# Rescheduling of the mixture stage: second-layer norms, shared-expert units of batch 0 and the state scan of batch 1 across the engines

A Trainium2 kernel in raw Bass, reviewed for correctness before it was run.

## The reference

~~~python
import numpy as np
import jax
import jax.numpy as jnp
def _softmax(x, axis=-1):
    return jax.nn.softmax(x, axis=axis)
def _gelu(x):
    return jax.nn.gelu(x, approximate=True)
def _silu(x):
    return jax.nn.silu(x)
def _sigmoid(x):
    return jax.nn.sigmoid(x)
def _layernorm(x, axis=-1, eps=1e-05):
    m = jnp.mean(x, axis=axis, keepdims=True)
    v = jnp.var(x, axis=axis, keepdims=True)
    return (x - m) / jnp.sqrt(v + eps)
def _scatter_add(tgt, idx, src, axis=0):
    return tgt.at[idx].add(src)
def _segment_sum(src, seg, n):
    return jax.ops.segment_sum(src, seg, n)
kernel_name = 'mk_seq_postln_d2_jaxref_r8_0048f4'
def setup_inputs(seed: int=0):
    np.random.seed(seed)
    _w = jnp.asarray
    def _L0_attn_setup():
        import math
        import jax, jax.numpy as jnp
        import numpy as np
        B, S, D, H, DH = (2, 256, 128, 16, 64)
        INNER = H * DH
        def _l2norm(t):
            n = jnp.linalg.norm(t, axis=-1, keepdims=True)
            return t / jnp.maximum(n, 1e-12)
        key = jax.random.key(seed)
        k0, k1, k2, k3 = jax.random.split(key, 4)
        x = jax.random.normal(k0, (B, S, D), dtype=jnp.float32)
        w_q = jax.random.normal(k1, (D, INNER), dtype=jnp.float32) * 0.02
        w_kv = jax.random.normal(k2, (D, 2 * INNER), dtype=jnp.float32) * 0.02
        w_out = jax.random.normal(k3, (INNER, D), dtype=jnp.float32) * 0.02
        b_out = jnp.zeros((D,), dtype=jnp.float32)
        scale_init = -math.log(math.log2(S ** 2 - S))
        scale = jnp.full((1, H, 1, 1), scale_init, dtype=jnp.float32)
        return {'x': x, 'w_q': w_q, 'w_kv': w_kv, 'w_out': w_out, 'b_out': b_out, 'scale': scale}
    _L0_attn_in = _L0_attn_setup()
    def _L0_ffn_setup():
        import jax, jax.numpy as jnp
        import numpy as np
        B, S, H = (2, 256, 128)
        E, I, K = (8, 512, 2)
        def _moe_forward(x, gate_w, wg, wu, wd):
            b, s, h = x.shape
            x_flat = x.reshape(-1, h)
            logits = x_flat @ gate_w.T
            top_v, top_i = jax.lax.top_k(logits, K)
            probs = jax.nn.softmax(top_v.astype(jnp.float32), axis=-1).astype(logits.dtype)
            one_hot = jax.nn.one_hot(top_i, E, dtype=probs.dtype)
            combine = jnp.einsum('tk,tke->et', probs, one_hot)
            def body(acc, ws):
                wge, wue, wde, we = ws
                hidden = jax.nn.silu(x_flat @ wge.T) * (x_flat @ wue.T)
                return (acc + we[:, None] * (hidden @ wde.T), None)
            out, _ = jax.lax.scan(body, jnp.zeros_like(x_flat), (wg, wu, wd, combine))
            return out.reshape(b, s, h)
        key = jax.random.key(seed)
        ks = jax.random.split(key, 5)
        scale_h = 1.0 / np.sqrt(H)
        scale_i = 1.0 / np.sqrt(I)
        x = jax.random.normal(ks[0], (B, S, H), dtype=jnp.float32)
        gate_w = jax.random.normal(ks[1], (E, H), dtype=jnp.float32) * scale_h
        wg = jax.random.normal(ks[2], (E, I, H), dtype=jnp.float32) * scale_h
        wu = jax.random.normal(ks[3], (E, I, H), dtype=jnp.float32) * scale_h
        wd = jax.random.normal(ks[4], (E, H, I), dtype=jnp.float32) * scale_i
        return {'x': x, 'gate_w': gate_w, 'wg': wg, 'wu': wu, 'wd': wd}
    _L0_ffn_in = _L0_ffn_setup()
    def _L1_attn_setup():
        import jax, jax.numpy as jnp
        import numpy as np
        DT_MIN, DT_MAX = (0.001, 0.1)
        BSZ, SEQ, DM, DS = (8, 256, 128, 16)
        def _depthwise_conv(x, conv_w, conv_b):
            xc = jnp.transpose(x, (0, 2, 1))
            y = jax.lax.conv_general_dilated(xc, conv_w, window_strides=(1,), padding=[(1, 1)], feature_group_count=xc.shape[1], dimension_numbers=('NCH', 'OIH', 'NCH'))
            y = y + conv_b[None, :, None]
            return jnp.transpose(y, (0, 2, 1))
        key = jax.random.key(seed)
        ks = jax.random.split(key, 8)
        x = jax.random.normal(ks[0], (BSZ, SEQ, DM), jnp.float32)
        a_log = jax.random.normal(ks[1], (DM, DS), jnp.float32) * -0.5
        b = jax.random.normal(ks[2], (DM, DS), jnp.float32) * 0.02
        c = jax.random.normal(ks[3], (DM, DS), jnp.float32) * 0.02
        dt_w = jax.random.normal(ks[4], (DM, DM), jnp.float32) * (1.0 / np.sqrt(DM))
        dt_b = jnp.zeros((DM,), jnp.float32)
        conv_w = jax.random.normal(ks[5], (DM, 1, 3), jnp.float32) * (1.0 / np.sqrt(3.0))
        conv_b = jnp.zeros((DM,), jnp.float32)
        return {'x': x, 'a_log': a_log, 'b': b, 'c': c, 'dt_w': dt_w, 'dt_b': dt_b, 'conv_w': conv_w, 'conv_b': conv_b}
    _L1_attn_in = _L1_attn_setup()
    def _L1_ffn_setup():
        import jax, jax.numpy as jnp
        import numpy as np
        TOP_K = 2
        def _mlp(x, w_fc, w_proj):
            return jnp.square(jax.nn.relu(x @ w_fc.T)) @ w_proj.T
        key = jax.random.key(seed)
        ks = jax.random.split(key, 6)
        B, S, D, E = (4, 256, 128, 8)
        d_ff = 4 * D
        x = jax.random.normal(ks[0], (B, S, D), dtype=jnp.float32)
        router_w = jax.random.normal(ks[1], (E, D), dtype=jnp.float32) * 0.02
        w_fc = jax.random.normal(ks[2], (E, d_ff, D), dtype=jnp.float32) * 0.02
        w_proj = jax.random.normal(ks[3], (E, D, d_ff), dtype=jnp.float32) * 0.02
        shared_fc = jax.random.normal(ks[4], (d_ff, D), dtype=jnp.float32) * 0.02
        shared_proj = jax.random.normal(ks[5], (D, d_ff), dtype=jnp.float32) * 0.02
        return {'x': x, 'router_w': router_w, 'w_fc': w_fc, 'w_proj': w_proj, 'shared_fc': shared_fc, 'shared_proj': shared_proj}
    _L1_ffn_in = _L1_ffn_setup()
    _d = {'L0_attn_x': _L0_attn_in['x'], 'L0_attn_w_q': _L0_attn_in['w_q'], 'L0_attn_w_kv': _L0_attn_in['w_kv'], 'L0_attn_w_out': _L0_attn_in['w_out'], 'L0_attn_b_out': _L0_attn_in['b_out'], 'L0_attn_scale': _L0_attn_in['scale'], 'L0_ffn_gate_w': _L0_ffn_in['gate_w'], 'L0_ffn_wg': _L0_ffn_in['wg'], 'L0_ffn_wu': _L0_ffn_in['wu'], 'L0_ffn_wd': _L0_ffn_in['wd'], 'L1_attn_a_log': _L1_attn_in['a_log'], 'L1_attn_b': _L1_attn_in['b'], 'L1_attn_c': _L1_attn_in['c'], 'L1_attn_dt_w': _L1_attn_in['dt_w'], 'L1_attn_dt_b': _L1_attn_in['dt_b'], 'L1_attn_conv_w': _L1_attn_in['conv_w'], 'L1_attn_conv_b': _L1_attn_in['conv_b'], 'L1_ffn_router_w': _L1_ffn_in['router_w'], 'L1_ffn_w_fc': _L1_ffn_in['w_fc'], 'L1_ffn_w_proj': _L1_ffn_in['w_proj'], 'L1_ffn_shared_fc': _L1_ffn_in['shared_fc'], 'L1_ffn_shared_proj': _L1_ffn_in['shared_proj']}
    _x0 = _d['L0_attn_x']
    _d['L0_attn_x'] = jax.random.normal(jax.random.fold_in(jax.random.key(seed), 1), (2, 1024, 128), dtype=_x0.dtype)
    del _x0
    return _d
def reference(L0_attn_x, L0_attn_w_q, L0_attn_w_kv, L0_attn_w_out, L0_attn_b_out, L0_attn_scale, L0_ffn_gate_w, L0_ffn_wg, L0_ffn_wu, L0_ffn_wd, L1_attn_a_log, L1_attn_b, L1_attn_c, L1_attn_dt_w, L1_attn_dt_b, L1_attn_conv_w, L1_attn_conv_b, L1_ffn_router_w, L1_ffn_w_fc, L1_ffn_w_proj, L1_ffn_shared_fc, L1_ffn_shared_proj):
    def _L0_attn_ref(x, w_q, w_kv, w_out, b_out, scale):
        import math
        import jax, jax.numpy as jnp
        import numpy as np
        B, S, D, H, DH = (2, 256, 128, 16, 64)
        INNER = H * DH
        def _l2norm(t):
            n = jnp.linalg.norm(t, axis=-1, keepdims=True)
            return t / jnp.maximum(n, 1e-12)
        b, s, _ = x.shape
        h = scale.shape[1]
        q = (x @ w_q).reshape(b, s, h, -1).transpose(0, 2, 1, 3)
        kv = x @ w_kv
        k, v = jnp.split(kv, 2, axis=-1)
        k = k.reshape(b, s, h, -1).transpose(0, 2, 1, 3)
        v = v.reshape(b, s, h, -1).transpose(0, 2, 1, 3)
        q = _l2norm(q) * jnp.exp(scale)
        k = _l2norm(k)
        sim = jnp.einsum('bhid,bhjd->bhij', q, k)
        attn = jax.nn.softmax(sim, axis=-1)
        out = jnp.einsum('bhij,bhjd->bhid', attn, v)
        out = out.transpose(0, 2, 1, 3).reshape(b, s, h * out.shape[-1])
        return out @ w_out + b_out
    def _L0_ffn_ref(x, gate_w, wg, wu, wd):
        import jax, jax.numpy as jnp
        import numpy as np
        B, S, H = (2, 256, 128)
        E, I, K = (8, 512, 2)
        def _moe_forward(x, gate_w, wg, wu, wd):
            b, s, h = x.shape
            x_flat = x.reshape(-1, h)
            logits = x_flat @ gate_w.T
            top_v, top_i = jax.lax.top_k(logits, K)
            probs = jax.nn.softmax(top_v.astype(jnp.float32), axis=-1).astype(logits.dtype)
            one_hot = jax.nn.one_hot(top_i, E, dtype=probs.dtype)
            combine = jnp.einsum('tk,tke->et', probs, one_hot)
            def body(acc, ws):
                wge, wue, wde, we = ws
                hidden = jax.nn.silu(x_flat @ wge.T) * (x_flat @ wue.T)
                return (acc + we[:, None] * (hidden @ wde.T), None)
            out, _ = jax.lax.scan(body, jnp.zeros_like(x_flat), (wg, wu, wd, combine))
            return out.reshape(b, s, h)
        return _moe_forward(x, gate_w, wg, wu, wd)
    def _L1_attn_ref(x, a_log, b, c, dt_w, dt_b, conv_w, conv_b):
        import jax, jax.numpy as jnp
        import numpy as np
        DT_MIN, DT_MAX = (0.001, 0.1)
        BSZ, SEQ, DM, DS = (8, 256, 128, 16)
        def _depthwise_conv(x, conv_w, conv_b):
            xc = jnp.transpose(x, (0, 2, 1))
            y = jax.lax.conv_general_dilated(xc, conv_w, window_strides=(1,), padding=[(1, 1)], feature_group_count=xc.shape[1], dimension_numbers=('NCH', 'OIH', 'NCH'))
            y = y + conv_b[None, :, None]
            return jnp.transpose(y, (0, 2, 1))
        Bn, N, C = x.shape
        D = a_log.shape[1]
        xf = _depthwise_conv(x, conv_w, conv_b)
        dt = jax.nn.sigmoid(xf @ dt_w.T + dt_b) * (DT_MAX - DT_MIN) + DT_MIN
        A = -jax.nn.softplus(a_log)
        def step(s, inp):
            xt, dtt = inp
            expA = jnp.exp(dtt[..., None] * A)
            s = expA * s + (dtt * xt)[..., None] * b
            y = jnp.einsum('bcd,cd->bc', s, c)
            return (s, y)
        s0 = jnp.zeros((Bn, C, D), x.dtype)
        xs = (jnp.transpose(xf, (1, 0, 2)), jnp.transpose(dt, (1, 0, 2)))
        _, ys = jax.lax.scan(step, s0, xs)
        return jnp.transpose(ys, (1, 0, 2))
    def _L1_ffn_ref(x, router_w, w_fc, w_proj, shared_fc, shared_proj):
        import jax, jax.numpy as jnp
        import numpy as np
        TOP_K = 2
        def _mlp(x, w_fc, w_proj):
            return jnp.square(jax.nn.relu(x @ w_fc.T)) @ w_proj.T
        B, S, D = x.shape
        E = router_w.shape[0]
        T = B * S
        flat = x.reshape(T, D)
        logits = flat @ router_w.T
        probs = jax.nn.softmax(logits.astype(jnp.float32), axis=-1)
        topk_p, topk_i = jax.lax.top_k(probs, TOP_K)
        topk_w = (topk_p / jnp.maximum(topk_p.sum(-1, keepdims=True), 1e-09)).astype(flat.dtype)
        combine = jnp.zeros((T, E), dtype=flat.dtype)
        combine = combine.at[jnp.arange(T)[:, None], topk_i].add(topk_w)
        out = jnp.zeros_like(flat)
        for e in range(E):
            out = out + _mlp(flat, w_fc[e], w_proj[e]) * combine[:, e:e + 1]
        out = out + _mlp(flat, shared_fc, shared_proj)
        return out.reshape(B, S, D)
    x = L0_attn_x
    x = _layernorm(x + _L0_attn_ref(x, L0_attn_w_q, L0_attn_w_kv, L0_attn_w_out, L0_attn_b_out, L0_attn_scale), axis=-1)
    x = _layernorm(x + _L0_ffn_ref(x, L0_ffn_gate_w, L0_ffn_wg, L0_ffn_wu, L0_ffn_wd), axis=-1)
    x = _layernorm(x + _L1_attn_ref(x, L1_attn_a_log, L1_attn_b, L1_attn_c, L1_attn_dt_w, L1_attn_dt_b, L1_attn_conv_w, L1_attn_conv_b), axis=-1)
    x = _layernorm(x + _L1_ffn_ref(x, L1_ffn_router_w, L1_ffn_w_fc, L1_ffn_w_proj, L1_ffn_shared_fc, L1_ffn_shared_proj), axis=-1)
    return x
_drawn_inputs = setup_inputs
def setup_inputs(seed=0):
    import zlib
    import numpy as np
    out = dict(_drawn_inputs(seed))
    spreads = {'L0_attn_b_out': (0.0, 0.1),
     'L0_attn_scale': (-2.772235631942749, 0.6),
     'L1_attn_dt_b': (0.0, 0.8),
     'L1_attn_conv_b': (0.0, 0.8)}
    factors = {'L0_attn_w_q': 8.0,
     'L0_attn_w_out': 2.725,
     'L1_attn_a_log': 8.0,
     'L1_attn_b': 8.0,
     'L1_attn_c': 8.0,
     'L1_attn_dt_w': 8.0,
     'L1_attn_conv_w': 8.0,
     'L1_ffn_router_w': 3.235,
     'L1_ffn_w_fc': 3.11,
     'L1_ffn_w_proj': 2.85}
    for name, (base, spread) in spreads.items():
        noise = np.random.default_rng([zlib.crc32(name.encode()), seed]).standard_normal(out[name].shape)
        drawn = base * np.exp(spread * noise) if base else spread * noise
        out[name] = jnp.asarray(drawn.astype(out[name].dtype))
    for name, factor in factors.items():
        out[name] = (out[name] * factor).astype(out[name].dtype)
    return out
~~~

## The kernel before

This version passed the check below.

Parts that the change does not touch are left out, as marked.

~~~python
import concourse.bass as bass
from concourse import mybir
from contextlib import ExitStack
F32 = mybir.dt.float32
F16 = mybir.dt.float16
BF16 = mybir.dt.bfloat16
U32 = mybir.dt.uint32
ALU = mybir.AluOpType
ACT = mybir.ActivationFunctionType
AX = mybir.AxisListType.X
P = 128
B, S, D = 2, 1024, 128
T = B * S
NT = T // P
H, DH = 16, 64
QKV = 3 * DH
E = 8
FF = 512
NC = FF // P
DS = 16
EPS = 1e-5
def high(ap):
# ... lines 23 to 26 left out
SLOTS = 16
QW = 256
KT = 4
PB = 5
LAG = 3
PJ = 8
VW = 130
STK = 5 * DH
WCH = 4
TAIL = 32
RESIDUAL_AT = 14
GROUP_AT = (0, 3, 5, 7)
SUM_AT = (1, 4, 6, 8)
VALUE_AT = (1, 4, 9, 15)
VALUE_LOW_AT = (1, 4, 10, 15)
NORM_AT = (4, 6, 8, 10)
TURN_AT = (6, 8, 9, 10, 11, 12, 13, 14)
OUT_TURN_AT = (24, 28, 31, 32, 35, 36, 37, 41)
OUT_AT = (41, 44, 46, 50, 58, 60, 62, 63)
UP_HIGH_AT = (18, 26)
UP_LOW_AT = (20, 28)
# ... lines 48 to 66 left out
class Semaphores:
    def __init__(self, nc, tag):
        self.nc, self.tag, self.made = nc, tag, []
    def __call__(self, name):
        self.made.append(self.nc.alloc_semaphore(name=f"{name}_{self.tag}"))
# ... lines 72 to 75 left out
class Constants:
# ... lines 77 to 83 left out
    def sync(self, eng):
# ... lines 85 to 92 left out
        for b in range(B):
            eng.dma_start(t["xs"][b].rearrange("(j p) c -> p j c", p=P),
                          t["zero"][:, :].unsqueeze(1).to_broadcast([P, TILES, 2 * D])).then_inc(self.s_cleared, 16)
        eng.wait_ge(self.s_loaded, 16 * len(loads))
        eng.wait_ge(self.s_down, 16)
        eng.wait_ge(self.s_cleared, 16 * B)
# ... lines 99 to 132 left out
def attention(nc, io, t):
    es = ExitStack()
    sem = Semaphores(nc, "at")
    def sb(name, shape, dt):
        return es.enter_context(nc.sbuf_tensor(name, shape, dt))
    def ps(name, shape, dt):
        return es.enter_context(nc.psum_tensor(name, shape, dt))
    with es:
# ... lines 141 to 155 left out
        QK = sb("QK", [P, 2, 3, T], F16)
        V = sb("V", [P, 2, NT, VW], F16)
# ... lines 158 to 162 left out
        OT = sb("OT", [P, PJ, 2, P], F32)
# ... lines 164 to 169 left out
        SC = [ps(f"SC{i}", [P, KT, QW], F32) for i in range(2)]
        OP = [ps(f"OP{i}", [P, 512], F32) for i in range(2)]
# ... lines 172 to 217 left out
        def heads(eng, emit, constants=None):
# ... lines 219 to 223 left out
            for s in range(TAIL):
                emit(H // 2, s)
                if s == SLOTS // 2 and constants:
                    constants(eng)
        def projection_bank(h, j):
            return OP[0] if isinstance(h, int) and h == 0 and j % 2 else M0
        def chunk(c):
            return slice(c * H * QKV // WCH, (c + 1) * H * QKV // WCH)
        def out_bank(i, u):
            return SC[0][:, 0, :] if isinstance(i, int) and i == H // 2 - 1 and u % 2 else M0[:, 0:2 * P]
        def ended(i):
            return isinstance(i, int) and i == H // 2
        def prepares(i, s):
            return not (isinstance(i, int) and 2 * i + s // SLOTS >= H - 1)
        def started(i, back):
            return not (isinstance(i, int) and i - back < 0)
        def exists(i, back):
            return started(i, back) and not (ended(i) and not back)
        @block.sync
        def _(eng):
# ... lines 244 to 260 left out
        def _(eng):
# ... lines 262 to 265 left out
            def m1_free(h, j, i, s, here=0):
                wait(eng, s_turned_read_vector, 4 if h else (j + 1) // 2)
                wait(eng, s_turned_read_scalar, 8 * h - 4 + j if h else j // 2)
                wait(eng, s_out_turned_read, 8 * i + out_before(s + here, turn_slot))
            def proj(h, j):
# ... lines 271 to 306 left out
            def av(i, s):
# ... lines 308 to 317 left out
                for kt in range(KT):
                    tile = bat * 8 + kh * KT + kt
                    for r in range(2):
                        hi = high(Pr[:, n % PB, kt, P * r:P * r + P])[:, 1::2]
                        lo = Pl[:, n % PB, kt, P * r:P * r + P]
                        at = VW * r
                        first = kh == 0 and kt == 0 and r == 0
                        last = kh == 1 and kt == KT - 1 and r == 1
                        eng.matmul(OP[u % 2][:, at:at + 129], hi, V[:, b, tile, 0:129],
                                   start=first, stop=False, skip_group_check=True)
# ... lines 328 to 341 left out
            def slot(i, s):
                h, sh = 2 * i + s // SLOTS, s % SLOTS
                pj, tp = before(proj_slot, sh), before(tp_slot, sh)
                if not prepares(i, s):
                    pj, tp = (0, 0) if ended(i) or s >= SLOTS else (pj, tp)
                nh = H if not prepares(i, s) else h + 1
                if isinstance(i, int) and i == 0 and s == SLOTS:
                    eng.wait_ge(s_w_low, WCH)
                if not ended(i):
                    scores(i, s)
                if s >= LAG and not ended(i):
                    av(i, s - LAG)
                elif s < LAG and started(i, 1):
                    av(i - 1, s + 2 * SLOTS - LAG)
                if (x := out_unit(s, turn_slot)) and exists(i, x[0]):
                    m1_free(nh, tp, i, s)
                    out_transposes(i - x[0], x[1])
                if (x := out_unit(s, out_slot)) and exists(i, x[0]):
                    if ended(i):
                        wait(eng, s_exps, 2 * SLOTS * (H // 2))
                        wait(eng, s_out_added, 8 * i + out_before(s, out_slot) - 1)
                    else:
                        m0_free(nh, pj, i, s)
                    out_product(i - x[0], x[1])
# ... lines 366 to 385 left out
        def _(eng):
# ... lines 387 to 421 left out
            def slot(i, s):
                h, sh = 2 * i + s // SLOTS, s % SLOTS
                if isinstance(i, int) and i == 0 and s == TURN_AT[0]:
                    eng.wait_ge(s_w_low, WCH)
                if not ended(i):
                    exps(i, s)
                if (x := out_unit(s, turn_slot)) and exists(i, x[0]):
                    read_out_transposes(i - x[0], x[1])
                if prepares(i, s):
                    prepare(h + 1, (s // SLOTS + 1) % 2, sh)
                if s in UP_HIGH_AT and not ended(i):
                    high_up(i, UP_HIGH_AT.index(s))
            def high_up(i, c):
                wait(eng, s_up_loaded, 16 * i + 16)
# ... lines 436 to 462 left out
        def _(eng):
# ... lines 464 to 536 left out
            def slot(i, s):
                h, sh = 2 * i + s // SLOTS, s % SLOTS
                if not ended(i):
                    low_probs(i, s)
                if isinstance(i, int) and i == 0:
                    if s == RESIDUAL_AT:
                        start_residual()
                if (x := out_unit(s, out_slot)) and exists(i, x[0]):
                    if isinstance(i, int) and i < 2:
                        eng.wait_ge(s_residual, 1)
                    add_out(i - x[0], x[1])
                if prepares(i, s):
                    prepare(h + 1, (s // SLOTS + 1) % 2, sh)
                if s % 2 == 0:
                    if s >= 4 and not ended(i):
                        read_out(i, s - 4)
                    elif s < 4 and started(i, 1):
                        read_out(i - 1, s + 2 * SLOTS - 4)
                if s in UP_LOW_AT and not ended(i):
                    low_up(i, UP_LOW_AT.index(s))
            def low_up(i, c):
                wait(eng, s_up_high, 2 * i + c + 1)
# ... lines 559 to 584 left out
        def _(eng):
# ... lines 586 to 619 left out
            def slot(i, s):
# ... lines 621 to 623 left out
                if s % 2 == 0:
                    if s >= 4 and not ended(i):
                        divide(i, s - 4)
                    elif s < 4 and started(i, 1):
                        divide(i - 1, s + 2 * SLOTS - 4)
            for m in (t["ident16"], t["ident32"]):
                eng.memset(m[:, :], 0.0).then_inc(s_ident, 1)
            eng.memset(half[:, :], -0.5).then_inc(s_half, 1)
            eng.wait_ge(s_ident, 2)
            for m in (t["ident16"], t["ident32"]):
                eng.affine_select(out=m[:, :], in_=m[:, :], compare_op=ALU.not_equal, fill=1.0, base=0,
                                  pattern=[[-1, P]], channel_multiplier=1).then_inc(s_ident, 1)
            constants.clear(eng)
            eng.wait_ge(s_half, 1)
            inverse_norms(0, 0, 0)
            for g in range(4):
                if g < 3:
                    inverse_norms(0, 0, g + 1)
                low_values(0, 0, g)
                low_parts(0, 0, g)
            heads(eng, slot, constants.gpsimd)
    sem.end()
TB = NT // B
TILES = 23
SORTED = TILES * P
LAG2 = 2
CHUNK = 6
CHUNKS = 4
HR = 3
YR = 8
NEA = 4
DT_MIN = 0.001
DT_RANGE = 0.1 - 0.001
SHARED_0 = 2 * TILES
SPARSE_2 = SHARED_0 + TB
SHARED_1 = SPARSE_2 + TILES
SPARSE_3 = SHARED_1 + TB
UNITS = SPARSE_3 + TILES
TURN_1 = SHARED_0 - 1
STEP_1 = SHARED_0 + 4
TURN_2 = SPARSE_2 + 8
STATES = (0, 2, 4, 7, 10, 12, 14, 16)
def states_behind(u):
    k = u - SPARSE_2 + 1
    return range(STATES[k], STATES[k + 1]) if 0 <= k < len(STATES) - 1 else ()
def sorted_tile(u):
    for phase, first in enumerate((0, TILES, SPARSE_2, SPARSE_3)):
        if first <= u < first + TILES:
            return phase, u - first
    return None
def sorted_before(u):
    return sum(sorted_tile(v) is not None for v in range(u))
def shared_tile(u):
    for b, first in enumerate((SHARED_0, SHARED_1)):
        if first <= u < first + TB:
            return b, u - first
    return None
def shared_before(u):
    return sum(shared_tile(v) is not None for v in range(u))
NORMS = ((0, 0), (0, 1), (1, 0), (2, 0), (1, 1), (2, 1), (3, 0), (3, 1))
def norm_number(l, b):
    return NORMS.index((l, b))
def chunk_tiles(c):
    return slice(CHUNK * c, min(CHUNK * c + CHUNK, TILES))
def mixtures(nc, io, t, out):
    es = ExitStack()
    sem = Semaphores(nc, "mx")
    with es:
        def sb(name, shape, dt):
            return es.enter_context(nc.sbuf_tensor(name, shape, dt))
        x, xs, ys = t["x"], t["xs"], t["ys"]
        xT = sb("xT", [P, T], F32)
        xl = sb("xl", [P, T], F16)
        w1h = sb("w1h", [P, (E + 1) * FF], F16)
        w1l = sb("w1l", [P, (E + 1) * FF], F16)
# ... lines 699 to 707 left out
        yg = sb("yg", [P, 2, TB, D], F32)
        scratch = sb("scratch", [P, 3 + NEA, S], F32)
        xf, sg, us = scratch[:, 0, :], scratch[:, 1, :], scratch[:, 2, :]
        ea = scratch[:, 3:3 + NEA, :]
        stage = scratch[:, :, :].rearrange("p a s -> p (a s)")[:, 0:(E + 1) * FF]
        st = sb("st", [P, HR, S], F32)
        diag = sb("diag", [P, DS, P], F32)
        stats = sb("stats", [P, B, TB, 6], F32)
        mv = sb("mv", [P, B, TB, 2], F32)
# ... lines 717 to 732 left out
        AB = [es.enter_context(nc.psum_tensor(f"AB{i}", [P, 512], F32)) for i in range(2)]
        UB = [es.enter_context(nc.psum_tensor(f"UB{i}", [P, 512], F32)) for i in range(2)]
        YB = [es.enter_context(nc.psum_tensor(f"YB{i}", [P, 512], F32)) for i in range(2)]
        DB = es.enter_context(nc.psum_tensor("DB", [P, 512], F32))
        XB = es.enter_context(nc.psum_tensor("XB", [P, 512], F32))
        (s_w1_loaded, s_wd1_loaded, s_w1_high, s_w1_low, s_diag) = (
            sem(n) for n in ("w1_loaded", "wd1_loaded", "w1_high", "w1_low", "diag"))
        (s_stats, s_mv, s_ve, s_rstd, s_nmr, s_rows, s_turned, s_xT, s_xl, s_state_added) = (
            sem(n) for n in ("stats", "mv", "ve", "rstd", "nmr", "rows", "turned", "xT", "xl", "state_added"))
        (s_logits, s_largest, s_differences, s_indices, s_index_values, s_one_hot, s_mask, s_exp, s_denominator,
         s_first_weight, s_second_weight, s_ranks, s_over, s_tile_counts, s_tile_ends, s_bases, s_positions,
# ... lines 744 to 753 left out
        (s_sorted_turned, s_sorted_read, s_gate_products, s_up_products, s_activated, s_hidden, s_squared,
         s_down_products, s_down_read, s_shared_added, s_combined, s_out) = (
            sem(n) for n in ("sorted_turned", "sorted_read", "gate_products", "up_products", "activated", "hidden",
                             "squared", "down_products", "down_read", "shared_added", "combined", "out"))
        (s_convolved, s_step_products, s_sigmoids, s_step_inputs, s_decays, s_states, s_state_products) = (
            sem(n) for n in ("convolved", "step_products", "sigmoids", "step_inputs", "decays", "states",
                             "state_products"))
        block = es.enter_context(nc.Block())
        def turn_bank(l, b, h):
            return (UB if l == 2 else YB)[h]
        def route_bank(ph):
            return (DB, XB, UB[0], UB[0])[ph]
        @block.sync
        def _(eng):
            def load(ph, c):
                J = TILES * ph
                js = chunk_tiles(c)
                eng.wait_ge(s_scattered[ph], 16 * 2 * TB)
                wait(eng, s_sorted_turned, J - TILES + js.stop)
                rows = xs[ph % 2].rearrange("(j p) c -> p j c", p=P)
                eng.dma_start(xg[:, js, :], rows[:, js, :]).then_inc(s_sorted_loaded[c], 16)
            def store(ph, j):
                J = TILES * ph + j
                eng.wait_ge(s_down_read, J + 1)
                eng.dma_start(ys[ph % 2][P * j:P * j + P, :], yb[:, J % YR, :]).then_inc(s_y_stored[J % YR], 16)
            def store_out(b):
                n = norm_number(3, b)
                rows = out[b].rearrange("(t p) d -> p t d", p=P)
                for h in range(2):
                    eng.wait_ge(s_rows, TB * n + 4 * h + 4)
                    at = TB * b + 4 * h
                    eng.dma_start(rows[:, 4 * h:4 * h + 4, :], x[:, at:at + 4, :]).then_inc(s_out, 16)
            eng.dma_start(stage, io["up1"]).then_inc(s_w1_loaded, 16)
            eng.dma_start(wd1[:, :], io["wd1"]).then_inc(s_wd1_loaded, 16)
# ... lines 788 to 808 left out
        def _(eng):
            def turn(l, b):
                n = norm_number(l, b)
                for h in range(2):
# ... lines 813 to 843 left out
            def sorted_turn(u):
                ph, j = sorted_tile(u)
                J = TILES * ph + j
                if j % CHUNK == 0:
# ... lines 848 to 857 left out
            def load_offsets(u):
                ph, j = sorted_tile(u)
                if j % CHUNK == 0:
                    eng.wait_ge(s_weight_offsets, ph + 1)
# ... lines 862 to 865 left out
                    for i, value in enumerate(values):
                        weight_at[u + i] = value
            def up_products(u):
                if sorted_tile(u):
                    load_offsets(u)
                    l, first = sorted_tile(u)[0] // 2, weight_at[u]
                    eng.wait_ge(s_sorted_read, sorted_before(u) + 1)
                    xh, xlo = xgT[:, u % HR, 0, :], xgT[:, u % HR, 1, :]
                else:
                    b, k = shared_tile(u)
                    l, first = 1, E * FF
# ... lines 877 to 879 left out
                wait(eng, s_activated, u - 1)
                if u == SHARED_0:
                    eng.wait_ge(s_w1_low, E + 1)
                wh, wl = up[l]
# ... lines 884 to 890 left out
                if l == 0:
# ... lines 892 to 898 left out
                    mm.then_inc(s_up_products, 1)
            def down_products(u):
                if sorted_tile(u):
                    l, first = sorted_tile(u)[0] // 2, weight_at[u]
                else:
                    l, first = 1, E * FF
                if l == 0:
                    eng.wait_ge(s_hidden, u + 1)
                else:
                    wait(eng, s_squared, u + 1 - 2 * TILES)
                if u == SHARED_0:
                    eng.wait_ge(s_wd1_loaded, 16)
                wait(eng, s_down_read, sorted_before(u))
# ... lines 912 to 915 left out
                mm.then_inc(s_down_products, 1)
            def step_products(b):
                eng.wait_ge(s_convolved, 3 * b + 3)
                eng.wait_ge(s_xT, 2 * norm_number(1, b) + 2)
                for h in range(2):
                    eng.matmul(turn_bank(1, b, h)[:, :], t["dtw"][:, :], xf[:, 512 * h:512 * h + 512], start=True,
                               stop=True).then_inc(s_step_products, 1)
            def state_products(b, n):
                N = DS * b + n
                if n == 0:
                    eng.wait_ge(s_sigmoids, 2 * b + 2)
                    wait(eng, s_state_added, 2 * b)
                    eng.wait_ge(s_diag, DS)
                eng.wait_ge(s_states, N + 1)
                for k in range(TB):
                    mm = eng.matmul(YB[k // 4][:, P * (k % 4):P * (k % 4) + P], st[:, N % HR, P * k:P * k + P],
                                    diag[:, n, :], start=n == 0 and k % 4 == 0, stop=n == DS - 1 and k % 4 == 3,
                                    skip_group_check=True)
                mm.then_inc(s_state_products, 1)
            turn(0, 0)
            logits(0)
            turn(0, 1)
            logits(1)
            ranks(0)
            ranks(1)
            sorted_turn(0)
            for u in range(SHARED_0 + LAG2):
                if u + 1 < SHARED_0:
                    sorted_turn(u + 1)
                if u < SHARED_0:
                    up_products(u)
                if u >= LAG2:
                    down_products(u - LAG2)
                if u == TURN_1:
                    turn(1, 0)
                if u == TURN_1 + 1:
                    step_products(0)
            for n in range(DS):
                state_products(0, n)
            turn(2, 0)
            logits(2)
            ranks(2)
            turn(1, 1)
            for u in range(SHARED_0, UNITS + LAG2):
                if u + 1 < UNITS and sorted_tile(u + 1):
                    sorted_turn(u + 1)
                if u < UNITS:
                    up_products(u)
                if u >= SHARED_0 + LAG2:
                    down_products(u - LAG2)
                if u == STEP_1:
                    step_products(1)
                for n in states_behind(u):
                    state_products(1, n)
                if u == TURN_2:
                    turn(2, 1)
                    logits(3)
                if u == TURN_2 + 2:
                    ranks(3)
        @block.scalar
        def _(eng):
            def rows(l, b):
                n = norm_number(l, b)
                for k in range(TB):
                    eng.wait_ge(s_nmr, 2 * n + k // 4 + 1)
                    xk = x[:, TB * b + k, :]
                    eng.activation(xk, xk, ACT.Identity, bias=nmr[:, b, k:k + 1], scale=rstd[:, b, k:k + 1]).then_inc(
                        s_rows, 1)
            def read(l, b):
                n = norm_number(l, b)
                for h in range(2):
                    eng.wait_ge(s_turned, 2 * n + h + 1)
                    at = b * S + 512 * h
                    eng.activation(xT[:, at:at + 512], turn_bank(l, b, h)[:, :], ACT.Copy).then_inc(s_xT, 1)
            def split_high(ph):
                l, b = ph // 2, ph % 2
                eng.wait_ge(s_rows, TB * norm_number(2 * l, b) + TB)
                eng.activation(split[:, b, :, 0:D], x[:, TB * b:TB * b + TB, :], ACT.Copy).then_inc(s_split_high, 1)
            def weights(ph):
                b = ph % 2
                eng.wait_ge(s_differences, ph + 1)
                eng.activation(ex[:, b, :], df[:, b, :], ACT.Exp).then_inc(s_exp, 1)
            def w1_high(e):
                eng.wait_ge(s_w1_loaded, 16)
                eng.activation(w1h[:, FF * e:FF * e + FF], stage[:, FF * e:FF * e + FF], ACT.Copy).then_inc(s_w1_high, 1)
            def sorted_read(u):
                J = sorted_before(u)
# ... lines 1003 to 1005 left out
                eng.activation(xgT[:, u % HR, :, :].rearrange("p m s -> p (m s)"), XB[:, :].bitcast(F16)[:, 0:2 * P],
                               ACT.Copy).then_inc(s_sorted_read, 1)
            def activate(u):
                eng.wait_ge(s_gate_products, u + 1)
                if u < 2 * TILES:
# ... lines 1011 to 1017 left out
            def down_read(u):
                J = sorted_before(u)
                eng.wait_ge(s_down_products, u + 1)
                wait(eng, s_y_stored[J % YR], 16 * (J // YR))
                eng.activation(yb[:, J % YR, :], DB[:, 0:D], ACT.Copy).then_inc(s_down_read, 1)
            def sigmoids(b):
                wait(eng, s_decays, DS * b)
                for h in range(2):
                    eng.wait_ge(s_step_products, 2 * b + h + 1)
                    eng.activation(sg[:, 512 * h:512 * h + 512], turn_bank(1, b, h)[:, :], ACT.Tanh,
                                   bias=t["dtb_half"][:, 0:1], scale=0.5).then_inc(s_sigmoids, 1)
            def decays(b, n):
                N = DS * b + n
                eng.wait_ge(s_sigmoids, 2 * b + 2)
                wait(eng, s_states, N - NEA + 1)
                eng.activation(ea[:, N % NEA, :], sg, ACT.Exp, bias=t["A_least"][:, n:n + 1],
                               scale=t["A_step"][:, n:n + 1]).then_inc(s_decays, 1)
            rows(0, 0)
            read(0, 0)
            split_high(0)
            rows(0, 1)
            read(0, 1)
            split_high(1)
            weights(0)
            weights(1)
            sorted_read(0)
            for u in range(SHARED_0 + LAG2):
                if u + 1 < SHARED_0:
                    sorted_read(u + 1)
                if u < SHARED_0:
                    activate(u)
                if u >= LAG2:
                    down_read(u - LAG2)
                if u < E + 1:
                    w1_high(u)
                if u == TURN_1:
                    rows(1, 0)
                if u == TURN_1 + 1:
                    read(1, 0)
            sigmoids(0)
            for n in range(DS):
                decays(0, n)
            rows(2, 0)
            read(2, 0)
            split_high(2)
            weights(2)
            rows(1, 1)
            read(1, 1)
            for u in range(SHARED_0, UNITS + LAG2):
                if u + 1 < UNITS and sorted_tile(u + 1):
                    sorted_read(u + 1)
                if u < UNITS:
                    activate(u)
                if u >= SHARED_0 + LAG2 and sorted_tile(u - LAG2):
                    down_read(u - LAG2)
                if u == STEP_1:
                    sigmoids(1)
                    for n in range(NEA):
                        decays(1, n)
                for n in states_behind(u):
                    if n + NEA < DS:
                        decays(1, n + NEA)
                if u == TURN_2:
                    rows(2, 1)
                    read(2, 1)
                    split_high(3)
                if u == TURN_2 + 1:
                    weights(3)
                if u == SPARSE_3 + 21:
                    rows(3, 0)
            rows(3, 1)
        @block.vector
        def _(eng):
            def statistics(l, b, halves=range(2)):
                n = norm_number(l, b)
                for h in halves:
                    ks = range(4 * h, 4 * h + 4)
                    for k in ks:
                        if l in (1, 3):
                            eng.wait_ge(s_combined, 2 * TB * (l - 1 + b) + TB * h + 4 + k % 4 + 1)
                        if l == 2:
                            eng.wait_ge(s_state_added, 2 * b + h + 1)
                        eng.bn_stats(stats[:, b, k, :], x[:, TB * b + k, :]).then_inc(s_stats, 1)
                    for k in ks:
                        eng.wait_ge(s_stats, TB * n + k + 1)
                        eng.bn_aggr(mv[:, b, k, :], stats[:, b, k, :]).then_inc(s_mv, 1)
                    eng.wait_ge(s_mv, TB * n + 4 * h + 4)
                    eng.tensor_scalar(ve[:, b, 4 * h:4 * h + 4], mv[:, b, 4 * h:4 * h + 4, 1], EPS, None,
                                      ALU.add).then_inc(s_ve, 1)
            def shifts(l, b, halves=range(2)):
                n = norm_number(l, b)
                for h in halves:
# ... lines 1110 to 1188 left out
            def hidden(u):
# ... lines 1190 to 1192 left out
                eng.tensor_tensor(hid[:, u % HR, :], act[:, u % 2, :], UB[u % 2][:, :], ALU.mult).then_inc(s_hidden, 1)
            def add_shared(u):
                b, k = shared_tile(u)
                eng.wait_ge(s_down_products, u + 1)
                xk = x[:, TB * b + k, :]
                eng.tensor_tensor(xk, xk, DB[:, 0:D], ALU.add).then_inc(s_shared_added, 1)
            def combine(ph, h):
                b = ph % 2
                eng.wait_ge(s_gathered[ph][h], 16 * TB)
                if ph > 1:
                    eng.wait_ge(s_shared_added, TB * b + TB)
                for k in range(2):
                    for i in range(4 * h, 4 * h + 4):
# ... lines 1206 to 1208 left out
                        eng.scalar_tensor_tensor(out=xi, in0=yg[:, k, i, :], scalar=pk[:, b, k, i:i + 1], in1=xi,
                                                 op0=ALU.mult, op1=ALU.add).then_inc(s_combined, 1)
            def finish(ph):
                for h in range(2):
                    combine(ph, h)
                    statistics(ph // 2 * 2 + 1, ph % 2, (h,))
            def add_states(b):
                wait(eng, s_state_products, DS * b + DS)
                for h in range(2):
                    at = TB * b + 4 * h
                    eng.tensor_tensor(x[:, at:at + 4, :], x[:, at:at + 4, :],
                                      YB[h][:, :].rearrange("p (r c) -> p r c", r=4), ALU.add).then_inc(
                                          s_state_added, 1)
            def low(b):
                for h in range(2):
                    eng.wait_ge(s_xT, 2 * norm_number(2, b) + h + 1)
# ... lines 1225 to 1237 left out
            def step_inputs(b):
                eng.wait_ge(s_sigmoids, 2 * b + 2)
                eng.wait_ge(s_convolved, 3 * b + 3)
                wait(eng, s_states, DS * b)
                eng.scalar_tensor_tensor(out=us, in0=sg, scalar=1.0 + 2.0 * DT_MIN / DT_RANGE, in1=xf, op0=ALU.add,
                                         op1=ALU.mult).then_inc(s_step_inputs, 1)
            def scan(b, n):
                N = DS * b + n
                eng.wait_ge(s_step_inputs, b + 1)
                eng.wait_ge(s_decays, N + 1)
                wait(eng, s_state_products, N - HR + 1)
                eng.tensor_tensor_scan(st[:, N % HR, :], ea[:, N % NEA, :], us, 0.0, ALU.mult, ALU.add).then_inc(
                    s_states, 1)
            statistics(0, 0)
            statistics(0, 1)
            shifts(0, 0)
            shifts(0, 1)
            choose(0)
            split_low(0)
            probabilities(0)
            place(0)
            choose(1)
            split_low(1)
            probabilities(1)
            place(1)
            for u in range(SHARED_0):
                hidden(u)
                if u < E + 1:
                    w1_low(u)
                elif u < E + 1 + DS // 2:
                    diagonal(2 * (u - E - 1))
                    diagonal(2 * (u - E - 1) + 1)
                if u == 33:
                    combine(0, 0)
                if u == 41:
                    combine(0, 1)
                    statistics(1, 0)
                if u == 43:
                    shifts(1, 0)
            convolve(0)
            step_inputs(0)
            for n in range(DS):
                scan(0, n)
            add_states(0)
            statistics(2, 0)
            finish(1)
            shifts(2, 0)
            choose(2)
            split_low(2)
            probabilities(2)
            place(2)
            shifts(1, 1)
            low(0)
            convolve(1)
            for k in range(4):
                add_shared(SHARED_0 + k)
            step_inputs(1)
            for n in range(DS):
                scan(1, n)
                if n in (0, 1, 3, 6):
                    add_shared(SHARED_0 + 4 + (0, 1, 3, 6).index(n))
            add_states(1)
            statistics(2, 1)
            shifts(2, 1)
            choose(3)
            split_low(3)
            probabilities(3)
            place(3)
            low(1)
            for u in range(TB):
                add_shared(SHARED_1 + u)
            finish(2)
            shifts(3, 0)
            finish(3)
            shifts(3, 1)
        @block.gpsimd
        def _(eng):
            def inverse_deviations(l, b):
                n = norm_number(l, b)
                for h in range(2):
                    hs = slice(4 * h, 4 * h + 4)
                    eng.wait_ge(s_ve, 2 * n + h + 1)
                    eng.tensor_tensor(rstd[:, b, hs], ve[:, b, hs], t["half"][:, 0:1].to_broadcast([P, 4]),
                                      ALU.pow).then_inc(s_rstd, 1)
            def scatter(ph, first=None):
                b = ph % 2
                eng.wait_ge(s_slots, ph + 1)
                eng.wait_ge(s_split_low, ph + 1)
                for k in range(2):
                    for i in range(TB):
                        if first is not None:
                            wait(eng, s_gate_products, first + TB * k + i)
                        eng.indirect_dma_start(
                            out=xs[b], out_offset=bass.IndirectOffsetOnAxis(ap=slots[:, b, k, i:i + 1], axis=0),
                            in_=split[:, b, i, :], in_offset=None).then_inc(s_scattered[ph], 16)
            def gather(ph, first=None):
                b = ph % 2
                for r in range(YR):
                    wait(eng, s_y_stored[r], 16 * len(range(r, TILES * ph + TILES, YR)))
                wait(eng, s_combined, 2 * TB * ph)
                for m in range(2 * TB):
                    h, k, i = m // TB, m % TB // 4, m // TB * 4 + m % 4
                    if first is not None:
                        wait(eng, s_gate_products, first + m)
                    eng.indirect_dma_start(
                        out=yg[:, k, i, :], out_offset=None, in_=ys[b],
                        in_offset=bass.IndirectOffsetOnAxis(ap=slots[:, b, k, i:i + 1], axis=0)).then_inc(
                            s_gathered[ph][h], 16)
            inverse_deviations(0, 0)
            inverse_deviations(0, 1)
            scatter(0)
            scatter(1, -3)
            gather(0, 25)
            inverse_deviations(1, 0)
            gather(1)
            inverse_deviations(2, 0)
            inverse_deviations(1, 1)
            scatter(2)
            inverse_deviations(2, 1)
            scatter(3, 66)
            gather(2, SPARSE_3 + 1)
            inverse_deviations(3, 0)
            gather(3)
            inverse_deviations(3, 1)
    sem.end()
def program(nc, io, out):
    ctx = ExitStack()
    with ctx:
        def sb(name, shape, dt):
            return ctx.enter_context(nc.sbuf_tensor(name, shape, dt))
        t = {
            "x": sb("x", [P, NT, D], F32),
            "ident16": sb("ident16", [P, P], F16),
            "ident32": sb("ident32", [P, P], F32),
            "tri16": sb("tri16", [P, P], F16),
            "ones16": sb("ones16", [P, P], F16),
            "zero": sb("zero", [P, 2 * D], F16),
            "mask": sb("mask", [P, B, (TB + 1) * E], F16),
            "half": sb("half", [P, 1], F32),
            "ones": sb("ones", [P, E], F32),
            "iota": sb("iota", [P, TILES], F32),
            "starts": sb("starts", [P, E], F32),
            "w0h": sb("w0h", [P, E * 2 * FF], F16),
            "w0l": sb("w0l", [P, E * 2 * FF], F16),
            "wd0": sb("wd0", [P, E * FF], F32),
            "gate": sb("gate", [P, E], F32),
            "router": sb("router", [P, E], F32),
            "dtw": sb("dtw", [P, D], F32),
            "dtb": sb("dtb", [P, 1], F32),
            "dtb_half": sb("dtb_half", [P, 1], F32),
            "cvw": sb("cvw", [P, 3], F32),
            "cvb": sb("cvb", [P, 1], F32),
            "A_step": sb("A_step", [P, DS], F32),
            "A_least": sb("A_least", [P, DS], F32),
            "bc": sb("bc", [P, DS], F32),
            "xs": [nc.dram_tensor(f"xs{b}", (SORTED, 2 * D), F16).ap() for b in range(B)],
            "ys": [nc.dram_tensor(f"ys{b}", (SORTED, D), F32).ap() for b in range(B)],
# ... lines 1395 to 1431 left out
def kernel(**inputs):
# ... lines 1433 to 1437 left out
    io = {k[3:]: nc.dram_tensor(k, a.shape, mybir.dt.from_np(a.dtype), kind="ExternalInput").ap()
          for k, a in arrays.items()}
    out = nc.dram_tensor("out", (B, S, D), F32, kind="ExternalOutput").ap()
# ... lines 1441 to 1443 left out
~~~

## The change

The change tightens the schedule around the state-space layer and the shared expert. Norm statistics start as soon as half a batch is combined, and the norm rows and turns move a few units earlier. The eight shared units of batch 0 get their own loop on the tensor and scalar engines. After them the first AHEAD = 10 state products of batch 1 run as a block, and the other six are spread over the first three sparse units of phase 2, so that the turn and routing of phase 3 can start at SPARSE_2 + 5 instead of + 8.

~~~diff
--- before.py
+++ after.py
@@ -658,15 +658,15 @@
 SPARSE_2 = SHARED_0 + TB
 SHARED_1 = SPARSE_2 + TILES
 SPARSE_3 = SHARED_1 + TB
 UNITS = SPARSE_3 + TILES
-TURN_1 = SHARED_0 - 1
-STEP_1 = SHARED_0 + 4
-TURN_2 = SPARSE_2 + 8
-STATES = (0, 2, 4, 7, 10, 12, 14, 16)
+TURN_1 = SHARED_0 - 2
+STEP_1 = SHARED_0 + 3
+AHEAD = 10
+TURN_2 = SPARSE_2 + 5
 def states_behind(u):
-    k = u - SPARSE_2 + 1
-    return range(STATES[k], STATES[k + 1]) if 0 <= k < len(STATES) - 1 else ()
+    n = AHEAD + 2 * (u - SPARSE_2)
+    return range(n, n + 2) if AHEAD <= n < DS else ()
 def sorted_tile(u):
     for phase, first in enumerate((0, TILES, SPARSE_2, SPARSE_3)):
         if first <= u < first + TILES:
             return phase, u - first
@@ -947,25 +947,32 @@
                 if u >= LAG2:
                     down_products(u - LAG2)
                 if u == TURN_1:
                     turn(1, 0)
-                if u == TURN_1 + 1:
-                    step_products(0)
+            step_products(0)
             for n in range(DS):
                 state_products(0, n)
             turn(2, 0)
             logits(2)
+            turn(1, 1)
             ranks(2)
-            turn(1, 1)
-            for u in range(SHARED_0, UNITS + LAG2):
-                if u + 1 < UNITS and sorted_tile(u + 1):
-                    sorted_turn(u + 1)
-                if u < UNITS:
+            for u in range(SHARED_0, SPARSE_2 + LAG2):
+                if u < SPARSE_2:
                     up_products(u)
                 if u >= SHARED_0 + LAG2:
                     down_products(u - LAG2)
                 if u == STEP_1:
                     step_products(1)
+            for n in range(AHEAD):
+                state_products(1, n)
+            sorted_turn(SPARSE_2)
+            for u in range(SPARSE_2, UNITS + LAG2):
+                if u + 1 < UNITS and sorted_tile(u + 1):
+                    sorted_turn(u + 1)
+                if u < UNITS:
+                    up_products(u)
+                if u >= SPARSE_2 + LAG2:
+                    down_products(u - LAG2)
                 for n in states_behind(u):
                     state_products(1, n)
                 if u == TURN_2:
                     turn(2, 1)
@@ -1049,32 +1056,37 @@
                 if u >= LAG2:
                     down_read(u - LAG2)
                 if u < E + 1:
                     w1_high(u)
+                if u == TURN_1 - 2:
+                    rows(1, 0)
                 if u == TURN_1:
-                    rows(1, 0)
-                if u == TURN_1 + 1:
                     read(1, 0)
             sigmoids(0)
             for n in range(DS):
                 decays(0, n)
             rows(2, 0)
             read(2, 0)
+            rows(1, 1)
+            read(1, 1)
             split_high(2)
             weights(2)
-            rows(1, 1)
-            read(1, 1)
-            for u in range(SHARED_0, UNITS + LAG2):
+            for u in range(SHARED_0, SPARSE_2):
+                activate(u)
+                if u == STEP_1:
+                    sigmoids(1)
+                    for n in range(NEA):
+                        decays(1, n)
+            for n in range(NEA, NEA + AHEAD):
+                decays(1, n)
+            sorted_read(SPARSE_2)
+            for u in range(SPARSE_2, UNITS + LAG2):
                 if u + 1 < UNITS and sorted_tile(u + 1):
                     sorted_read(u + 1)
                 if u < UNITS:
                     activate(u)
-                if u >= SHARED_0 + LAG2 and sorted_tile(u - LAG2):
+                if u >= SPARSE_2 + LAG2 and sorted_tile(u - LAG2):
                     down_read(u - LAG2)
-                if u == STEP_1:
-                    sigmoids(1)
-                    for n in range(NEA):
-                        decays(1, n)
                 for n in states_behind(u):
                     if n + NEA < DS:
                         decays(1, n + NEA)
                 if u == TURN_2:
@@ -1268,35 +1280,39 @@
                     diagonal(2 * (u - E - 1))
                     diagonal(2 * (u - E - 1) + 1)
                 if u == 33:
                     combine(0, 0)
+                    statistics(1, 0, (0,))
+                if u == 40:
+                    combine(0, 1)
+                    statistics(1, 0, (1,))
                 if u == 41:
-                    combine(0, 1)
-                    statistics(1, 0)
-                if u == 43:
                     shifts(1, 0)
             convolve(0)
             step_inputs(0)
             for n in range(DS):
                 scan(0, n)
             add_states(0)
             statistics(2, 0)
-            finish(1)
+            combine(1, 0)
+            statistics(1, 1, (0,))
             shifts(2, 0)
+            combine(1, 1)
+            statistics(1, 1, (1,))
             choose(2)
+            shifts(1, 1)
+            low(0)
             split_low(2)
             probabilities(2)
             place(2)
-            shifts(1, 1)
-            low(0)
             convolve(1)
-            for k in range(4):
-                add_shared(SHARED_0 + k)
+            add_shared(SHARED_0)
+            add_shared(SHARED_0 + 1)
             step_inputs(1)
             for n in range(DS):
                 scan(1, n)
-                if n in (0, 1, 3, 6):
-                    add_shared(SHARED_0 + 4 + (0, 1, 3, 6).index(n))
+                if n < TB - 2:
+                    add_shared(SHARED_0 + 2 + n)
             add_states(1)
             statistics(2, 1)
             shifts(2, 1)
             choose(3)
@@ -1353,9 +1369,9 @@
             inverse_deviations(2, 0)
             inverse_deviations(1, 1)
             scatter(2)
             inverse_deviations(2, 1)
-            scatter(3, 66)
+            scatter(3, 64)
             gather(2, SPARSE_3 + 1)
             inverse_deviations(3, 0)
             gather(3)
             inverse_deviations(3, 1)
~~~

## The check

The check is the build for the chip, then a run in the instruction-level simulator with its race detector on. The run must end, and the outputs must be finite and agree with the reference within bounds. The ways it can end:

A. it passes
B. a data race: two accesses to the same memory (SBUF, PSUM or DRAM) that nothing orders, a PSUM bank conflict among them
C. a semaphore race: a wait that different increments can meet, or an increment or clear that is not ordered with a wait and can change what the wait sees
D. deadlock or hang: instructions wait on each other for ever, whether the build finds the cycle, the simulator stops, or the run times out
E. NaN or inf turns up in an output or on the way
F. wrong values: finite, but they differ from the reference by more than the check allows
G. a read of memory that was never written or still holds another tile's data, or an access out of bounds
H. the build refuses the kernel: no space, an operand or instruction that the hardware rules do not allow, or a check of the builder such as low-precision accumulation
I. the chip stops the program with an error

## The review, before the run

Constants: SHARED_0 = 46, SPARSE_2 = 54, SHARED_1 = 77, SPARSE_3 = 85, UNITS = 108, TURN_1 = 44, STEP_1 = 49, TURN_2 = 59.

**Call coverage.** `states_behind` gives 10–11, 12–13 and 14–15 at u = 54, 55 and 56. With `range(AHEAD)` that makes all 16 state products. Scalar decays run 0–3, 4–13 and 14–15. `add_shared` covers 46, 47 and 48–53. `sorted_turn(SPARSE_2)` and `sorted_read(SPARSE_2)` are hoisted and called once. `down_products` covers 46–53, then 54–107. All safe.

**Norm counters.** Statistics, shifts, rows, turns and reads still run in the order of `NORMS`. Splitting `statistics(1, b, (h,))` keeps `s_stats`, `s_mv` and `s_ve` contiguous. After `combine(0, 0)`, `s_combined` is 8, and the first half waits for 5 to 8. Safe.

**Earlier turn of (1, 0).** `rows(1, 0)` at scalar unit 42 needs `shifts(1, 0)`, which follows `hidden(41)`. `combine(0, 1)` at vector unit 40 needs gathers whose last wait is `s_gate_products` >= 40, met by unit 39. No cycle. YB is idle there, and `step_products(0)` waits for `s_xT`.

**Reordering after batch 0's scan.** Scalar runs `rows(2, 0)`, `read(2, 0)`, `rows(1, 1)`, `read(1, 1)`, `split_high(2)`. Tensor runs `turn(2, 0)`, `logits(2)`, `turn(1, 1)`, `ranks(2)`. Vector runs `choose(2)`, `shifts(1, 1)`, `low(0)`, `split_low(2)`. Each wait points to earlier work. `turn(1, 1)` reuses YB after `add_states(0)`, because `statistics(2, 0)` waits for `s_state_added` ahead of the shifts. `ranks(2)` in UB[0] is now immediately before the shared units; these are layer-1 units and appear to need only the gate bank AB, so UB[0] should not be overwritten.

**DB in the shared units.** This place deserves the least trust. `down_products(u)` writes DB and `add_shared(u)` reads `DB[:, 0:D]`. There is one region, so each product must wait for the preceding add. That wait is in the omitted lines after `wait(eng, s_down_read, sorted_before(u))`, presumably on `s_shared_added` with `shared_before(u)`. The former interleaving fits such a wait, and the earlier version could not have been free of races without one.

**The st ring against the shared adds.** `st` has HR = 3 slots, and `scan` has `wait(eng, s_state_products, N - HR + 1)`. Batch 0 leaves the count at 16.
- `scan(1, 0)`, `scan(1, 1)` and `scan(1, 2)` need 14, 15 and 16, so they run. `add_shared(48)`, `(49)` and `(50)` follow them, and `s_shared_added` reaches 5.
- `scan(1, 3)` has N = 19 and needs 17, which only `state_products(1, 0)` supplies.
- The vector engine issues `add_shared(51)` after `scan(1, 3)`, through `add_shared(SHARED_0 + 2 + n)`.
- The tensor engine reaches u = 54 of `range(SHARED_0, SPARSE_2 + LAG2)` and issues `down_products(52)`. It needs the adds of 46 to 51, a count of 6.
- `for n in range(AHEAD): state_products(1, n)` comes only after that loop, so the tensor engine cannot issue the first state product.

Tensor waits for the sixth shared add. Vector waits for the seventeenth state product. Each needed instruction stands behind the other's wait in an in-order stream. Scalar only adds decays, which themselves wait for scans.

In the old code `states_behind(53)` issued state products 0 and 1 before `down_products(52)`. Adds 46–49 also came before the scan, and add 51 followed `scan(1, 1)`. That is why the old order ran through.

**Before that point.** `step_products(1)` at u = 49 follows `down_products(47)`, which needs only `add_shared(46)`, and that precedes `step_inputs(1)`. `sigmoids(1)` follows. The run gets this far without an evident race. `scatter(3, 64)` and the later turn are never reached. Numerics, shapes and allocations are unchanged.

Chances: A 4%, B 3%, C 1%, D 89%, E 0.5%, F 1%, G 0.5%, H 0.5%, I 0.5%.

Forecast: D

## The result

The version deadlocked.

~~~text
DeadlockException: Deadlock detected!
simulate(): machine quiescent with 26 timeline(s) still parked — deadlock:
  core 0 I-15792: parked on SemWait { wait: SyncWait { sync_type: semaphore, id: 172, ant_name: Some("down_read_mx"), wait_mode: sem_ge_imm, wait_value: Some(47), wait_reg: None }, receive_overhead_ns: 0 }
  core 0 I-22061: parked on DeviceAcquire { device: Engine { engine: PE, component: WAIT_STAGE }, role: OTHER, parts: DeviceParts { mask: 65535, mode: 0 } }
  core 0 I-22061: parked on SemWait { wait: SyncWait { sync_type: semaphore, id: 173, ant_name: Some("shared_added_mx"), wait_mode: sem_ge_imm, wait_value: Some(6), wait_reg: None }, receive_overhead_ns: 29 }
  core 0 I-22062: parked on DeviceAcquire { device: Engine { engine: PE, component: WAIT_STAGE }, role: OTHER, parts: DeviceParts { mask: 65535, mode: 0 } }
  core 0 I-22063: parked on DeviceAcquire { device: Engine { engine: PE, component: WAIT_STAGE }, role: OTHER, parts: DeviceParts { mask: 65535, mode: 0 } }
  core 0 I-22064: parked on DeviceAcquire { device: Engine { engine: PE, component: WAIT_STAGE }, role: OTHER, parts: DeviceParts { mask: 65535, mode: 0 } }
  core 0 I-22067: parked on DeviceAcquire { device: Engine { engine: PE, component: WAIT_STAGE }, role: OTHER, parts: DeviceParts { mask: 65535, mode: 0 } }
  core 0 I-26450: parked on SemWait { wait: SyncWait { sync_type: semaphore, id: 181, ant_name: Some("states_mx"), wait_mode: sem_ge_imm, wait_value: Some(20), wait_reg: None }, receive_overhead_ns: 8 }
  core 0 I-26452: parked on DeviceAcquire { device: Engine { engine: Activation, component: WAIT_STAGE }, role: OTHER, parts: DeviceParts { mask: 65535, mode: 0 } }
  core 0 I-27850: parked on SemWait { wait: SyncWait { sync_type: semaphore, id: 182, ant_name: Some("state_products_mx"), wait_mode: sem_ge_imm, wait_value: Some(17), wait_reg: None }, receive_overhead_ns: 7 }
  core 0 I-27852: parked on DeviceAcquire { device: Engine { engine: DVE, component: WAIT_STAGE }, role: OTHER, parts: DeviceParts { mask: 65535, mode: 0 } }
  core 0 I-27855: parked on DeviceAcquire { device: Engine { engine: DVE, component: WAIT_STAGE }, role: OTHER, parts: DeviceParts { mask: 65535, mode: 0 } }
  core 0 I-28472: parked on SemWait { wait: SyncWait { sync_type: semaphore, id: 107, ant_name: Some("ve_mx"), wait_mode: sem_ge_imm, wait_value: Some(11), wait_reg: None }, receive_overhead_ns: 35 }
  core 0 I-28474: parked on DeviceAcquire { device: Engine { engine: Pool, component: WAIT_STAGE }, role: OTHER, parts: DeviceParts { mask: 65535, mode: 0 } }
[cut]
~~~

## The repair

A later version passed the same check. Against the failing version:

~~~diff
--- before.py
+++ after.py
@@ -956,19 +956,21 @@
             turn(1, 1)
             ranks(2)
             for u in range(SHARED_0, SPARSE_2 + LAG2):
                 if u < SPARSE_2:
                     up_products(u)
                 if u >= SHARED_0 + LAG2:
                     down_products(u - LAG2)
                 if u == STEP_1:
                     step_products(1)
-            for n in range(AHEAD):
+                if u >= SPARSE_2 - 3:
+                    state_products(1, u - SPARSE_2 + 3)
+            for n in range(LAG2 + 3, AHEAD):
                 state_products(1, n)
             sorted_turn(SPARSE_2)
             for u in range(SPARSE_2, UNITS + LAG2):
                 if u + 1 < UNITS and sorted_tile(u + 1):
                     sorted_turn(u + 1)
                 if u < UNITS:
                     up_products(u)
                 if u >= SPARSE_2 + LAG2:
                     down_products(u - LAG2)
~~~

## Why

**The fault.** Two in-order instruction streams each hold back the increment that the other waits for. In the tensor stream, the new loop `for u in range(SHARED_0, SPARSE_2 + LAG2):` runs u = 46 to 55. Only after it comes `for n in range(AHEAD):` with `state_products(1, n)`. In the vector stream, `if n < TB - 2:` places `add_shared(SHARED_0 + 2 + n)` directly after `scan(1, n)`.

**Vector, counted.** Batch 0 leaves `s_states` and `s_state_products` at 16. The vector engine adds units 46 and 47. It then runs scans 0, 1 and 2 of batch 1, which need 14, 15 and 16 state products. Units 48, 49 and 50 are added after them, so `s_shared_added` stands at 5. `scan(1, 3)` has N = 19, and `wait(eng, s_state_products, N - HR + 1)` asks for 17. `add_shared(51)` stands behind that scan.

**Tensor, counted.** At u = 54 the loop calls `down_products(52)`. DB has one result region, and six shared units (46 to 51) come before unit 52. The wait itself is in a line that is left out, but the message shows it: `shared_added_mx` at `wait_value: Some(6)`. The increment to 6 is `add_shared(51)`. The increment to 17 is `state_products(1, 0)`, which stands behind u = 54 and u = 55 in the tensor stream.

So tensor waits for an add that stands behind vector's wait, and vector waits for a product that stands behind tensor's wait. The message shows both ends: `shared_added_mx` at 6, and `state_products_mx` at `wait_value: Some(17)`.

**The other parked engines follow.**
- Scalar waits for `states_mx` at 20. That is `decays(1, 7)`: N = 23, and 23 − 4 + 1 = 20, while only 19 scans have run.
- The wait on `ve_mx` at 11 is `inverse_deviations(2, 1)`, norm number 5, whose statistics follow the scans.
- The wait on `down_read_mx` at 47 is the store of the first sorted tile of phase 2, which lies beyond the block.

**Why the earlier order ran.** There `states_behind(53)` gave state products 0 and 1 before `down_products(52)`. The vector stream also added unit 51 after `scan(1, 1)`, which needs no product of batch 1.

**The repair.** `if u >= SPARSE_2 - 3:` with `state_products(1, u - SPARSE_2 + 3)` issues products 0 to 4 at u = 51 to 55.
- At u = 51, `down_products(49)` needs three adds, the last of which follows `scan(1, 0)`. Product 0 then raises the count to 17 and frees `scan(1, 3)`.
- At u = 54, `down_products(52)` needs add 51, which follows `scan(1, 3)`. It can now come.
- At u = 55, `down_products(53)` needs add 52, which follows `scan(1, 4)`. That scan needs 18, given by product 1 at u = 52.

This is a cure: no wait was weakened, and the increments now precede the waits that depend on them. By count, only products 0 and 1 are needed this early; issuing just those two was not run. `for n in range(LAG2 + 3, AHEAD):` only keeps each product from being issued twice. The norm, turn, routing and `scatter(3, 64)` changes are the same in the failing and the passing version.

Restoring the old vector order alone would not suffice by count. Unit 52 was then added after `scan(1, 3)`, so `down_products(53)` would wait for a seventh add behind the same missing product (not run).

**Not settled.** The instruction numbers are tied to loop trips only through the wait values, since the wait in `down_products` is not printed.

## On a chip

It would hang on a chip too: the cycle lies in the program's own waits and in the order of the streams. The Trainium skill's page "Debugging Trainium Hangs" lists an unsatisfiable set of semaphore waits as a cause of hangs, and its PSUM page says that the VectorE queue is strict FIFO and that matmuls start and complete in program order. No run on a chip is shown.

## The review in hindsight

The review named the cause and the letter. The deciding step was to set two counts side by side: "`scan(1, 3)` has N = 19 and needs 17, which only `state_products(1, 0)` supplies", and `down_products(52)` "needs the adds of 46 to 51, a count of 6". The message shows exactly 17 and 6. It then placed each missing increment in code order behind the other engine's wait, and showed why the old interleaving had run.

The argument depended on a wait in a left-out line of `down_products`. The review inferred it from DB having one region, said openly that it was presumed, and gave that place the least trust. The run confirmed the inference. Its remark that `scatter(3, 64)` is never reached also agrees with the run: the wait on `ve_mx` at 11 belongs to `inverse_deviations(2, 1)`, which stands before it on that queue.

No real flaw shows. The review could have said that the vector order was not the root, since the old vector order would by count still stop, one unit later.

## What to carry to other kernels

When interleaved work is regrouped into a loop followed by a block, list for each wait in the loop the increment it needs, and check that no instruction ahead of that increment waits for the block. Start a ring's count from what the earlier batch left: here three scans could run free, and the fourth needed the first product of the new batch. Do this across engines together, because each stream can look well ordered alone while two of them close a cycle.
